# A change to a kernel

A Trainium2 kernel in raw Bass. Each change is traced through the code before it is run; then its result is given, and at the end why.

## The inputs

From the reference program:

~~~python
kernel_name = 'mk_gnn_preln_d1_gnn_r8_6da32f'
_drawn_inputs = setup_inputs
def setup_inputs(seed: int=0):
    np.random.seed(seed)
    _w = jnp.asarray
    def _rec_inputs():
        import jax
        import jax.numpy as jnp
        _gk = jax.random.key(seed)
        x = -0.0003713 + 1 * jax.random.normal(jax.random.fold_in(_gk, 1), (6250, 256), jnp.float32)
        _s = jax.random.randint(jax.random.fold_in(_gk, 2), (50000,), 0, 6250, jnp.int32)
        _d = jax.random.randint(jax.random.fold_in(_gk, 3), (50000,), 0, 6250, jnp.int32)
        _loop = jnp.arange(6250, dtype=jnp.int32)
        src = jnp.concatenate([_s, _d, _loop])
        dst = jnp.concatenate([_d, _s, _loop])
        _o = jnp.argsort(dst, stable=True)
        src = src[_o]
        dst = dst[_o]
        edge_attr_2 = -0.000414295 + 0.999828 * jax.random.normal(jax.random.fold_in(_gk, 12), (106250, 2), jnp.float32)
        node_vec1 = jax.random.uniform(jax.random.fold_in(_gk, 13), (6250, 1), jnp.float32, 0.0, 0.999957)
        return (x, src, dst, edge_attr_2, node_vec1)
    x, src, dst, edge_attr_2, node_vec1 = _rec_inputs()
    def _L0_gnn_setup():
        import jax, jax.numpy as jnp
        import numpy as np
        N_NODES = 6250
        N_EDGES = 100000
        D = 256
        EPS = 1e-08
        BN_EPS = 1e-05
        key = jax.random.key(seed)
        ks = jax.random.split(key, 11)
        return {'h': jax.random.normal(ks[0], (N_NODES, D), jnp.float32), 'eig': jax.random.normal(ks[1], (N_EDGES, 2), jnp.float32), 'snorm_n': jax.random.uniform(ks[2], (N_NODES, 1), jnp.float32), 'W1': jax.random.normal(ks[3], (2 * D, D), jnp.float32) * (1.0 / np.sqrt(2 * D)), 'b1': jnp.zeros((D,), jnp.float32), 'W2': jax.random.normal(ks[4], (4 * D, D), jnp.float32) * (1.0 / np.sqrt(4 * D)), 'b2': jnp.zeros((D,), jnp.float32), 'gamma': jnp.ones((D,), jnp.float32), 'beta': jnp.zeros((D,), jnp.float32), 'src': jax.random.randint(ks[5], (N_EDGES,), 0, N_NODES, jnp.int64 if jax.config.jax_enable_x64 else jnp.int32), 'dst': jax.random.randint(ks[6], (N_EDGES,), 0, N_NODES, jnp.int64 if jax.config.jax_enable_x64 else jnp.int32)}
    _L0_gnn_all = _L0_gnn_setup()
    _L0_gnn_in = {k: v for k, v in _L0_gnn_all.items() if k in ('W1', 'b1', 'W2', 'b2', 'gamma', 'beta')}
    del _L0_gnn_all
    return {'x': x, 'src': src, 'dst': dst, 'edge_attr_2': edge_attr_2, 'node_vec1': node_vec1, 'L0_gnn_W1': _L0_gnn_in['W1'], 'L0_gnn_b1': _L0_gnn_in['b1'], 'L0_gnn_W2': _L0_gnn_in['W2'], 'L0_gnn_b2': _L0_gnn_in['b2'], 'L0_gnn_gamma': _L0_gnn_in['gamma'], 'L0_gnn_beta': _L0_gnn_in['beta']}
def setup_inputs(seed=0):
    import zlib
    import numpy as np
    out = dict(_drawn_inputs(seed))
    spreads = {'L0_gnn_b1': (0.0, 0.292),
     'L0_gnn_b2': (0.0, 0.1),
     'L0_gnn_gamma': (1.0, 0.2),
     'L0_gnn_beta': (0.0, 0.1)}
    factors = {}
    for name, (base, spread) in spreads.items():
        noise = np.random.default_rng([zlib.crc32(name.encode()), seed]).standard_normal(out[name].shape)
        drawn = base * np.exp(spread * noise) if base else spread * noise
        out[name] = jnp.asarray(drawn.astype(out[name].dtype))
    for name, factor in factors.items():
        out[name] = (out[name] * factor).astype(out[name].dtype)
    return out
~~~

## The kernel

This version passes the check below. Parts that the changes do not touch are left out, as marked.

~~~python
from contextlib import ExitStack
import concourse.bass as bass
from concourse import mybir
F32 = mybir.dt.float32
I32 = mybir.dt.int32
U32 = mybir.dt.uint32
ALU = mybir.AluOpType
ACT = mybir.ActivationFunctionType
AX_X = mybir.AxisListType.X
P = 128
D = 256
HALVES = D // P
SUMS = 3
TILES = 3
WINDOW = 32
# ... lines 16 to 18 left out
WORDS = 6
SRC, DST, REL, ONE = 0, 1, 2, 3
SUPER = 4
SEL = SUMS * WINDOW
# ... lines 23 to 25 left out
def build(nc, x, src, dst, eig, snorm, W1, b1, W2, b2, gamma, beta, out):
    N = x.shape[0]
    E = src.shape[0]
    tiles = -(-E // P)
    groups = -(-tiles // TILES)
    slots = groups * TILES
    units, rest = divmod(groups, GROUPS)
    margin = -(-N // units)
    NB = 2 * margin
    unit_pairs = units // 2
    PARTS = 2 * GROUPS
    last_nb = N - (unit_pairs * NB - margin)
    full, tail_rows = divmod(N, P)
    supers = full // SUPER
    pairs = supers // 2
    rounds = -(-N // P)
    EARLY = 2048
    NP = -(-max(N + WINDOW, rounds * P, 6 * SUPER * D) // 16) * 16
    rows_in = -(-slots // P)
    full_rb, rest_rows = divmod(E // P, P)
    tail_edges = E % P
    assert full % (2 * SUPER) == 0 and pairs >= 1 and 0 < tail_rows and unit_pairs > 4 and 0 < last_nb <= NB
    assert rows_in == full_rb + 1 and groups <= 512 and HALVES * NB <= 512 and slots * WORDS <= NP
    h_t_dram = nc.dram_tensor("h_t", [HALVES, P, (full + 1) * P], F32).ap()
    a_dram = nc.dram_tensor("a_rows", [N, D], F32).ap()
    xh_dram = nc.dram_tensor("x_plus_h", [N, D], F32).ap()
    rec_dram = nc.dram_tensor("edge_records", [P, slots, WORDS], F32).ap()
    ctx = ExitStack()
    with ctx:
        def sb(name, shape, dt=F32):
            return ctx.enter_context(nc.sbuf_tensor(name, shape, dt))
        def sem(name):
            return ctx.enter_context(nc.semaphore(name))
# ... lines 59 to 62 left out
        ring = sb("ring", [P, RING * TILES, D])
        w1b = sb("w1b", [P, HALVES, D])
        w2 = sb("w2", [P, 4 * HALVES, D])
        ident = sb("ident", [P, P])
        ones = sb("ones", [P, P])
        nodes_iota = sb("nodes_iota", [P, WINDOW])
        eps = sb("eps", [P, 1])
        b1_t = sb("b1_t", [P, HALVES])
        b2_t = sb("b2_t", [P, HALVES])
        gamma_t = sb("gamma_t", [P, HALVES])
        beta_t = sb("beta_t", [P, HALVES])
# ... lines 74 to 92 left out
        w1a = sel[:, :, :, :, :].rearrange("p a t v n -> p (a t v n)")[:, 0:HALVES * D].rearrange("p (h n) -> p h n", h=HALVES)
# ... lines 94 to 96 left out
        raw_i = [raw[:, k * raw_n:(k + 1) * raw_n].bitcast(I32).rearrange("p (r e) -> p r e", r=rows_in) for k in (0, 1)]
        raw_f = [raw[:, k * raw_n:(k + 1) * raw_n].rearrange("p (r e) -> p r e", r=rows_in) for k in (2, 3, 4)]
        mask = [plane[4][:, k * slots:(k + 1) * slots] for k in range(3)]
        eig_sb = plane[4][:, 3 * slots:3 * slots + 2 * raw_n].rearrange("p (r e) -> p r e", r=rows_in)
# ... lines 101 to 103 left out
        recs = plane[5][:, 0:slots * WORDS].rearrange("p (t k) -> p t k", k=WORDS)
        STRIDE = NP // 4
# ... lines 106 to 117 left out
        for s, first in zip(x_order, first_x):
# ... lines 119 to 121 left out
        def fin_x(k, u, n, rows):
            first = (2 * k + u) * STRIDE
# ... lines 124 to 143 left out
        bank = [ctx.enter_context(nc.psum_tensor(f"bank{k}", [P, 512], F32)) for k in range(8)]
        group_ps = [bank[0], bank[1]]
        def pick(v, rows):
            return ident[0:rows, v:v + 1].to_broadcast([rows, P])
        b_ps = bank[2][:, 0:HALVES * NB].rearrange("p (h n) -> p h n", h=HALVES)
        deg_bc = bank[3][:, 0:NB]
        abs_bc = bank[3][:, NB:2 * NB]
        w_bc = bank[4][:, 0:NB]
        inv_deg = bank[4][:, NB:2 * NB]
        inv_abs = bank[7][:, 0:NB]
        sn_bc = bank[6][:, 0:NB]
        out_ps = bank[5][:, 0:HALVES * NB].rearrange("p (h n) -> p h n", h=HALVES)
        t_ps = [bank[4 + p][:, :].rearrange("p (c h n) -> p c h n", c=2, h=HALVES) for p in (0, 1)]
        a_ps = [bank[6 + p][:, :].rearrange("p (c n) -> p c n", c=2) for p in (0, 1)]
        waits_carried = sem("waits_carried")
        small_loaded = sem("small_loaded")
        w_loaded = sem("w_loaded")
        edges_cleared = sem("edges_cleared")
        edges_loaded = sem("edges_loaded")
        consts = sem("consts")
        edges_float = sem("edges_float")
        edges_turned = sem("edges_turned")
        edges_copied = sem("edges_copied")
        base_spread = sem("base_spread")
# ... lines 168 to 223 left out
        y_ready = sems("y_ready", 2)
        y_turned = sems("y_turned", 2)
        fin_ready = sems("fin_ready", 2)
        out_stored = sems("out_stored", 2)
        def super_rows(t, k, u, n=SUPER, rows=P):
# ... lines 229 to 237 stand in the diff
                        work(k, u, SUPER, P)
            work(pairs, 0, 1, tail_rows)
        def staggered(engine, first, second, after_first=None, after_second=None):
            first(0, 0, SUPER, P)
            first(0, 1, SUPER, P)
            if after_first:
                after_first()
            second(0, 0, SUPER, P)
            if after_second:
                after_second()
            if pairs > 1:
                first(1, 0, SUPER, P)
                second(0, 1, SUPER, P)
            if pairs > 2:
                with engine.Fori(1, pairs - 1) as k:
                    first(k, 1, SUPER, P)
                    second(k, 0, SUPER, P)
                    first(k + 1, 0, SUPER, P)
                    second(k, 1, SUPER, P)
            k = pairs - 1
            if pairs > 1:
                first(k, 1, SUPER, P)
                second(k, 0, SUPER, P)
            first(pairs, 0, 1, tail_rows)
            second(k, 1, SUPER, P)
            second(pairs, 0, 1, tail_rows)
        def before(u, k):
            return (0, k + 1) if u else (1, k)
        def edge_loop(engine, unit, part, before_last=None):
            def pair(k, first_block=False):
                for parity in (0, 1):
                    work = None
                    if not (isinstance(k, int) and k == 0):
                        def work(q, parity=parity):
                            if first_block:
                                part(parity * GROUPS + q, 0, 0, margin)
                            else:
                                part(parity * GROUPS + q, k - 1, (k - 1) * NB - margin, NB)
                    unit(2 * k + parity, parity, k, GROUPS, work)
# ... lines 277 to 284 left out
            for a, n in tail:
                def work(q, parity=a % 2):
                    part(parity * GROUPS + q, unit_pairs - 1, (unit_pairs - 1) * NB - margin, NB)
                unit(a, a % 2, unit_pairs, n, work)
                last_pair_done += n
            for p in range(last_pair_done, PARTS):
                part(p, unit_pairs - 1, (unit_pairs - 1) * NB - margin, NB)
            if before_last:
                before_last()
            for p in range(PARTS):
                part(p, unit_pairs, unit_pairs * NB - margin, last_nb)
        def carry_waits(engine):
            engine.sem_inc(waits_carried, 1)
        def fast(engine):
            engine.wait_ge(flag_ready, 1)
            return engine.value_load(flag[0:1, 0:1], min_val=0, max_val=1)
        paired = unit_pairs * PARTS
# ... lines 302 to 337 stand in the diff
                    with sp.Fori(0, slots) as t:
                        sp.wait_ge(gen_added, r * slots + t + 1)
                        sp.dma_start(gen_rec, rec_dram[:, bass.ds(t, 1), :].rearrange("p t k -> p (t k)")).then_inc(gen_loaded, 16)
                sp.wait_ge(gen_added, rounds * slots + 1)
            sp.nop()
            def unit(a, parity, pair, n, work):
                sp.wait_ge(passed, a * GROUPS)
                sp.dma_start(rec[:, parity, 0:n * TILES, :], rec_dram[:, bass.ds(a * UNIT, n * TILES), :]
                             ).then_inc(rec_loaded[parity], 16)
                if work:
                    for q in range(n):
                        work(q)
            def load_block(p, j, start, w):
                if p == 0:
                    if not (isinstance(j, int) and j == 0):
                        sp.wait_ge(diff_ready, j)
                        sp.wait_ge(h_used, j)
                    sp.dma_start(h_blk[:, :, 0:w], h_t_dram[:, :, bass.ds(start, w)].rearrange("h p n -> p h n")
                                 ).then_inc(blk_loaded, 16)
            def load_again(s):
                k, u = divmod(s, 2)
                n, rows = (SUPER, P) if s < supers else (1, tail_rows)
                sp.dma_start(fin_x(k, u, n, rows), super_rows(x, k, u, n, rows)).then_inc(fx_loaded, 16)
            def load_part(p, j, start, w):
                load_block(p, j, start, w)
                if x_early and isinstance(j, int) and j in (unit_pairs - 2, unit_pairs - 1):
                    g = (j - (unit_pairs - 2)) * PARTS + p
                    if g in x_at and g < groups - paired + PARTS:
                        s = x_at.pop(g)
                        sp.wait_ge(passed, paired - PARTS + g + 1)
                        sp.wait_ge(blk_done, blocks_before_x(s))
                        load_again(s)
            def load_rest():
                for s in x_at.values():
                    sp.wait_ge(blk_done, unit_pairs - 1 if x_early else unit_pairs + 1)
                    load_again(s)
# ... lines 374 to 376 left out
            def store(k, u, n, rows):
                sp.wait_ge(fin_ready[u], k + 1)
                carry_waits(sp)
                sp.dma_start(super_rows(out, k, u, n, rows), fin_x(k, u, n, rows)).then_inc(out_stored[u], 16)
            all_supers(sp, store)
            sp.wait_ge(out_stored[0], 16 * (pairs + 1))
            sp.wait_ge(out_stored[1], 16 * pairs)
        @block.gpsimd
        def _(pool):
            pool.memset(raw_i[0][:, full_rb, :], 0).then_inc(edges_cleared, 1)
            pool.memset(raw_i[1][:, full_rb, :], -1).then_inc(edges_cleared, 1)
            pool.memset(eig_sb[:, full_rb, :], 0.0).then_inc(edges_cleared, 1)
            pool.memset(ident[:, :], 0.0).then_inc(consts, 1)
            pool.memset(ones[:, :], 1.0).then_inc(consts, 1)
# ... lines 391 to 404 left out
            def store_a(k, u, n, rows):
                for p in range(2 if n > 1 else 1):
                    pool.wait_ge(a_copied[u][p], k + 1)
                pool.dma_start(super_rows(a_dram, k, u, n, rows), a_sb[u][0:rows, 0:n, :]).then_inc(a_stored[u], 16)
            def store_recs():
                pool.wait_ge(recs_ready, 1)
                pool.dma_start(rec_dram, recs).then_inc(recs_stored, 16)
            def zero(p):
                pool.wait_ge(recs_ready, 1)
                pool.memset(plane[p], 0.0).then_inc(zeroed2, 1)
            store_a(0, 0, SUPER, P)
            store_a(0, 1, SUPER, P)
            store_recs()
            zero(3)
            if pairs > 1:
                store_a(1, 0, SUPER, P)
            zero(4)
            if pairs > 1:
                store_a(1, 1, SUPER, P)
            pool.wait_ge(recs_stored, 16)
            zero(5)
            if pairs > 2:
                with pool.Fori(2, pairs) as k:
                    for u in (0, 1):
                        store_a(k, u, SUPER, P)
            store_a(pairs, 0, 1, tail_rows)
            pool.wait_ge(a_stored[0], 16 * (pairs + 1))
            pool.wait_ge(a_stored[1], 16 * pairs)
            with pool.If(fast(pool) == 0):
                with pool.Fori(0, rounds) as r:
                    with pool.Fori(0, slots) as t:
                        pool.wait_ge(gen_loaded, 16 * (r * slots + t + 1))
                        pool.wait_ge(gen_added, r * slots + t + 1)
                        carry_waits(pool)
                        pool.indirect_dma_start(
                            out=gen_rows, out_offset=None, in_=a_dram,
                            in_offset=bass.IndirectOffsetOnAxis(ap=gen_rec[:, SRC:SRC + 1].bitcast(U32), axis=0),
                        ).then_inc(gen_gathered, 16)
                pool.wait_ge(gen_added, rounds * slots + 1)
                pool.wait_ge(gen_steps, rounds * slots + rounds + 1)
            pool.nop()
            def unit(a, parity, pair, n, work):
                pool.wait_ge(rec_loaded[parity], 16 * (pair + 1))
                for q in range(n):
                    pool.wait_ge(passed, a * GROUPS + q + 1)
                    carry_waits(pool)
                    for t in range(TILES):
                        pool.indirect_dma_start(
                            out=ring[:, q * TILES + t, :], out_offset=None, in_=a_dram,
                            in_offset=bass.IndirectOffsetOnAxis(
                                ap=rec[:, parity, q * TILES + t, SRC:SRC + 1].bitcast(U32), axis=0),
# ... lines 456 to 458 left out
            def scale_again(k, u, n, rows):
                if not (isinstance(k, int) and k == 0):
                    pool.wait_ge(fin_h_ready[u], k)
                m = bass.ds((2 * k + u) * SUPER, n) if n > 1 else slice(full, full + 1)
                pool.tensor_copy(rstd[u][:, 0:n], ln_scale[:, m])
                pool.tensor_copy(shift[u][:, 0:n], ln_shift[:, m]).then_inc(ln_back[u], 1)
            def residual(k, u, n, rows):
                pool.wait_ge(fin_h_ready[u], k + 1)
                to = fin_x(k, u, n, rows)
                pool.tensor_tensor(to, to, fin_h[u][0:rows, 0:n, :], ALU.add).then_inc(xh_ready[u], 1)
            staggered(pool, scale_again, residual)
# ... lines 470 to 490 stand in the diff
            def turn(k, u, n, rows):
                for p in range(2 if n > 1 else 1):
                    pe.wait_ge(h_ready[u], SUPER * k + min(2 * p + 2, n))
                    b, done = before(u, k)
                    pe.wait_ge(ht_copied[b][p], done)
                    for c in range(min(2, n)):
                        for h in range(HALVES):
                            last = pe.transpose(t_ps[p][:, c, h, 0:rows], h_sb[u][0:rows, 2 * p + c, h * P:(h + 1) * P],
                                                ident[0:rows, 0:rows])
                    last.then_inc(h_turned[u][p], 1)
            def a_product(k, u, n, rows):
                for p in range(2 if n > 1 else 1):
                    pe.wait_ge(ht_copied[u][p], k + 1)
                    b, done = before(u, k)
                    pe.wait_ge(a_copied[b][p], done)
                    for c in range(min(2, n)):
                        m = (2 * p + c) * P
                        for h in range(HALVES):
# ... lines 509 to 516 stand in the diff
                        pe.wait_ge(gen_sel_ready, r * slots + t + 1)
                        pe.wait_ge(gen_gathered, 16 * (r * slots + t + 1))
                        for h in range(HALVES):
                            pe.matmul(bank[h][:, 0:SUMS * P], gen_rows[:, h * P:(h + 1) * P],
                                      gen_sel[:, :, :].rearrange("p v n -> p (v n)"), start=True, stop=True)
                        pe.matmul(bank[2][0:SUMS, 0:P], gen_rec[:, ONE:ONE + SUMS], gen_sel[:, 0, :],
                                  start=True, stop=True).then_inc(gen_summed, 1)
                pe.wait_ge(gen_added, rounds * slots + 1)
            pe.nop()
            pe.sem_inc(passed, RING)
            def sum_group(a, parity, q):
# ... lines 528 to 531 left out
                pe.wait_ge(gathered[q], 16 * TILES * (a + 1))
                for t in range(TILES):
# ... lines 534 to 537 left out
                    last = pe.matmul(ps[0:SUMS, HALVES * SEL:HALVES * SEL + WINDOW],
                                     rec[:, parity, q * TILES + t, ONE:ONE + SUMS],
                                     sel[:, q % 2, t, 0, :], start=False, stop=(t == TILES - 1), skip_group_check=True)
                last.then_inc(passed, 1)
            def product(p, j, start, w):
# ... lines 543 to 547 left out
                if p < 2:
                    for h in range(HALVES):
                        last = pe.matmul(b_ps[:, p, 0:w], w1b[:, h, p * P:(p + 1) * P], h_blk[:, h, 0:w],
                                         start=(h == 0), stop=(h == HALVES - 1), skip_group_check=True)
                if p == 1:
                    last.then_inc(b_done, 1)
# ... lines 554 to 567 left out
                for i in range(*{2: (0, 2), 3: (2, 4), 4: (4, 7), 5: (7, 10), 6: (10, 13), 7: (13, 16)}.get(p, (0, 0))):
# ... lines 569 to 577 left out
                    last = pe.matmul(out_ps[:, ho, 0:w], w2[:, c * HALVES + h, ho * P:(ho + 1) * P], inputs[c][:, h, :],
                                     start=(i == 0), stop=(i >= 14), skip_group_check=True)
                    if i == 3:
                        last.then_inc(h_used, 1)
                    if i == 15:
                        last.then_inc(out_done, 1)
            def unit(a, parity, pair, n, work):
                for q in range(n):
                    sum_group(a, parity, q)
                    if work:
                        work(q)
            pe.wait_ge(sn_loaded, 16)
            edge_loop(pe, unit, product)
            def turn_back(k, u, n, rows):
                pe.wait_ge(y_ready[u], k + 1)
                pe.wait_ge(fin_ready[u], k)
                for c in range(n):
                    for h in range(HALVES):
                        m = c * P if n > 1 else 0
                        last = pe.transpose(bank[2 * u + c // 2][0:rows, (c % 2) * D + h * P:(c % 2) * D + (h + 1) * P],
                                            fin_y[u][:, h, m:m + rows], ident[:, :])
                last.then_inc(y_turned[u], 1)
            all_supers(pe, turn_back)
        @block.scalar
        def _(act):
            for w, to in ((W1[0:D, :], w1a), (W1[D:2 * D, :], w1b[:, :, :]), (W2, w2[:, :, :])):
# ... lines 604 to 624 stand in the diff
                act.wait_ge(scale_ready, 2 * k + u + 1)
                act.wait_ge(h_turned[u][1], k)
                for c in range(n):
                    act.activation(h_sb[u][0:rows, c, :], x_sb[u][0:rows, c, :], ACT.Relu, bias=shift[u][0:rows, c:c + 1],
                                   scale=rstd[u][0:rows, c:c + 1]).then_inc(h_ready[u], 1)
            def keep(k, u, n, rows):
                halves = range(2 if n > 1 else 1)
                act.wait_ge(ht_stored[u], 16 * k)
                for p in halves:
                    act.wait_ge(h_turned[u][p], k + 1)
                    if n > 1:
                        to = ht_sb[u][:, :, 2 * p * P:(2 * p + 2) * P].rearrange("p h (c n) -> p c h n", c=2)
                        act.activation(to, t_ps[p], ACT.Copy).then_inc(ht_copied[u][p], 1)
                    else:
                        act.activation(ht_sb[u][:, :, 0:rows], t_ps[p][:, 0, :, 0:rows], ACT.Copy).then_inc(ht_copied[u][p], 1)
                for p in halves:
                    act.wait_ge(ht_copied[u][p], k + 1)
                carry_waits(act)
                if n > 1:
                    to = h_t_dram[:, :, bass.ds((2 * k + u) * (SUPER * P), n * P)]
                else:
                    to = h_t_dram[:, :, full * P:full * P + rows]
# ... lines 647 to 653 stand in the diff
                act.wait_ge(a_done[u][0], pairs + 1 - u)
            act.activation(sums[0:SUMS, EARLY:NP], table[0:SUMS, 0, 0, EARLY:NP], ACT.Copy).then_inc(sums_zeroed, 1)
            act.wait_ge(sums_zeroed, 2)
            act.dma_start(sn_row, snorm.rearrange("n k -> k n")).then_inc(sn_loaded, 16)
            act.wait_ge(small_loaded, 64)
            def normal_again(k, u, n, rows):
                act.wait_ge(ln_back[u], k + 1)
                if not (isinstance(k, int) and k == 0):
                    act.wait_ge(xh_ready[u], k)
                of = fin_x(k, u, n, rows)
                for c in range(n):
                    last = act.activation(fin_h[u][0:rows, c, :], of[:, c, :], ACT.Relu,
                                          bias=shift[u][0:rows, c:c + 1], scale=rstd[u][0:rows, c:c + 1])
                last.then_inc(fin_h_ready[u], 1)
# ... lines 668 to 683 left out
            def block_part(p, j, start, w):
                if p == 1:
# ... lines 686 to 688 left out
                    for h in range(HALVES):
                        last = act.activation(b_rows[:, h, 0:w], b_ps[:, h, 0:w], ACT.Identity, bias=b1_t[:, h:h + 1])
                    last.then_inc(b_ready, 1)
                if p == 2:
# ... lines 693 to 695 left out
                    act.activation(sn[:, 0:w], sn_bc[:, 0:w], ACT.Copy).then_inc(sn_ready, 1)
# ... lines 697 to 709 left out
            def activate(k, u, n, rows):
                act.wait_ge(y_turned[u], k)
                w = n * P if n > 1 else rows
                m = bass.ds((2 * k + u) * (SUPER * P), w) if n > 1 else bass.ds(full * P, w)
                for h in range(HALVES):
                    last = act.activation(fin_y[u][:, h, 0:w], table[:, 0, h, m], ACT.Relu, bias=bn_shift[:, h:h + 1],
                                          scale=bn_scale[:, h:h + 1])
                last.then_inc(y_ready[u], 1)
            some_again(0 if x_early else 2)
            finish_stats()
            activate(0, 0, SUPER, P)
            activate(0, 1, SUPER, P)
            some_again(len(left))
            if pairs > 1:
                with act.Fori(1, pairs) as k:
                    for u in (0, 1):
                        activate(k, u, SUPER, P)
            activate(pairs, 0, 1, tail_rows)
        @block.vector
        def _(dve):
            chained = [0]
            def link(ins):
                chained[0] += 1
                ins.then_inc(prep, 1)
                dve.wait_ge(prep, chained[0])
            rel = recs[:, :, REL]
            def take_records():
                dve.tensor_copy(nodes_iota[:, :], iota_i[:, 0:WINDOW])
                dve.memset(recs[:, :, ONE], 1.0)
                dve.wait_ge(edges_copied, 3 * (-(-rows_in // 4)))
                dve.scalar_tensor_tensor(out=recs[:, :, ONE + 1], in0=recs[:, :, ONE + 2], scalar=-1.0,
                                         in1=recs[:, :, ONE + 2], op0=ALU.mult, op1=ALU.max)
                dve.wait_ge(base_spread, 1)
                link(dve.tensor_tensor(recs[:, :, REL].rearrange("p (g t) -> p g t", t=TILES),
                                       recs[:, :, DST].rearrange("p (g t) -> p g t", t=TILES),
                                       bank[0][:, 0:groups].unsqueeze(2).to_broadcast([P, groups, TILES]), ALU.subtract))
                link(dve.tensor_single_scalar(mask[0], rel, 0.0, ALU.is_ge))
                link(dve.scalar_tensor_tensor(out=mask[1], in0=rel, scalar=float(WINDOW - 1), in1=mask[0],
                                              op0=ALU.is_le, op1=ALU.mult))
                link(dve.tensor_reduce(count[:, 0:1], mask[1], AX_X, ALU.add))
            def cast_votes():
                dve.wait_ge(thresholds, 2 if groups > paired else 1)
                link(dve.tensor_copy(mask[0][:, 0:groups], thr_i[:, 0:groups]))
                link(dve.tensor_tensor(mask[2][:, 0:groups], mask[0][:, 0:groups], bank[0][:, 0:groups], ALU.is_le))
                link(dve.tensor_reduce(count[:, 1:2], mask[2][:, 0:groups], AX_X, ALU.add))
                dve.tensor_tensor(vote, count[:, 0:1], count[:, 1:2], ALU.add).then_inc(voted, 1)
            def set_flag():
                dve.wait_ge(vote_sum, 1)
                link(dve.tensor_single_scalar(ok, bank[1][:, 0:1], float(E + P * groups), ALU.is_equal))
# ... lines 759 to 761 left out
                base_f = recs[0:1, 0:slots:TILES, DST]
# ... lines 763 to 768 left out
            def statistics(k, u, n, rows):
                s = 2 * k + u
                dve.wait_ge(x_loaded[u], 16 * (k + 1))
                for c in range(n):
                    last = dve.bn_stats(stats6[0:rows, c, :], x_sb[u][0:rows, c, :])
                last.then_inc(ln_steps, 1)
                dve.wait_ge(ln_steps, 2 * s + 1)
                carry_waits(dve)
                for c in range(n):
                    last = dve.bn_aggr(mv[u][0:rows, c, :], stats6[0:rows, c, :])
                last.then_inc(var_ready, 1)
                dve.wait_ge(std_ready, s + 1)
                dve.reciprocal(rstd[u][0:rows, 0:n], std[u][0:rows, 0:n]).then_inc(ln_steps, 1)
                dve.wait_ge(ln_steps, 2 * s + 2)
                dve.wait_ge(var_ready, s + 1)
                dve.scalar_tensor_tensor(out=shift[u][0:rows, 0:n], in0=mv[u][0:rows, 0:n, 0], scalar=-1.0,
                                         in1=rstd[u][0:rows, 0:n], op0=ALU.mult, op1=ALU.mult).then_inc(scale_ready, 1)
                m = bass.ds(s * SUPER, n) if n > 1 else slice(full, full + 1)
                dve.tensor_copy(ln_scale[0:rows, m], rstd[u][0:rows, 0:n])
                dve.wait_ge(scale_ready, s + 1)
                dve.tensor_copy(ln_shift[0:rows, m], shift[u][0:rows, 0:n])
# ... lines 790 to 794 left out
            def keep_a(k, u, n, rows):
                m = min(2, n)
                if not (isinstance(k, int) and k == 0):
                    dve.wait_ge(a_stored[u], 16 * k)
                for p in range(2 if n > 1 else 1):
                    dve.wait_ge(a_done[u][p], k + 1)
# ... lines 801 to 814 stand in the diff
                    for u in (0, 1):
# ... lines 816 to 823 stand in the diff
                dve.wait_ge(a_done[u][0], pairs + 1 - u)
                dve.wait_ge(a_done[u][1], pairs)
            dve.memset(sums[0:SUMS, 0:EARLY], 0.0).then_inc(sums_zeroed, 1)
            dve.wait_ge(sums_zeroed, 2)
            dve.wait_ge(zeroed, 3)
            dve.wait_ge(zeroed2, 3)
            with dve.If(fast(dve) == 0):
                dve.sem_inc(gen_added, 1)
                for m in range(P // WINDOW):
                    last = dve.tensor_single_scalar(gen_nodes[:, m * WINDOW:(m + 1) * WINDOW], nodes_iota[:, :],
                                                    float(m * WINDOW), ALU.add)
                last.then_inc(gen_steps, 1)
                with dve.Fori(0, rounds) as r:
                    with dve.Fori(0, slots) as t:
# ... lines 838 to 860 left out
            def select(a, parity, pair, q):
# ... lines 862 to 867 left out
                dve.tensor_tensor(s[:, :, 0, :], nodes_iota[:, :].unsqueeze(1).to_broadcast([P, TILES, WINDOW]),
                                  r[:, :, REL:REL + 1].to_broadcast([P, TILES, WINDOW]), ALU.is_equal).then_inc(sel_steps, 1)
# ... lines 870 to 887 left out
            def value(v, spread, inverse, j, n, nodes, w):
                to = table[:, v, :, nodes]
# ... lines 890 to 893 left out
            def part(p, j, start, w):
                nodes = bass.ds(start, w)
                if p == 1:
                    dve.wait_ge(added, groups + 1 if isinstance(j, int) and j == unit_pairs else (j + 1) * PARTS + 1)
# ... lines 898 to 912 left out
                if p == PARTS:
                    dve.wait_ge(out_done, j + 1)
                    dve.wait_ge(sn_ready, j + 1)
                    for h in range(HALVES):
                        last = dve.scalar_tensor_tensor(out=table[:, 0, h, nodes], in0=out_ps[:, h, 0:w],
                                                        scalar=b2_t[:, h:h + 1], in1=sn[:, 0:w], op0=ALU.add, op1=ALU.mult)
                    step(j, STEPS, last)
                    for h in range(HALVES):
                        last = dve.bn_stats(bn[:, h, bass.ds(j, 1), :].rearrange("p a k -> p (a k)"), table[:, 0, h, nodes])
                    last.then_inc(blk_done, 1)
# ... lines 923 to 942 left out
            dve.wait_ge(small_loaded, 64)
# ... lines 944 to 953 left out
            dve.wait_ge(blk_done, unit_pairs + 1)
            for h in range(HALVES):
                last = dve.bn_aggr(bn_mv[:, h, :], bn[:, h, :, :].rearrange("p a k -> p (a k)"))
            last.then_inc(bn_var, 1)
# ... lines 958 to 961 left out
            dve.tensor_tensor(bn_shift, beta_t[:, :], bn_shift, ALU.subtract).then_inc(bn_ready, 1)
            def finish(k, u, n, rows):
                dve.wait_ge(xh_ready[u], k + 1)
                dve.wait_ge(y_turned[u], k + 1)
                for c in range(0, n, 2):
                    m = min(2, n)
                    to = fin_x(k, u, n, rows)[:, c:c + m, :]
                    last = dve.tensor_tensor(to, to, bank[2 * u + c // 2][0:rows, 0:m * D].rearrange("p (c n) -> p c n", c=m), ALU.add)
                last.then_inc(fin_ready[u], 1)
# ... lines 971 to 988 left out
~~~

## The check

Each version is built for the chip and then run in the instruction-level simulator with its race detector on. The run must end, and the outputs must be finite and agree with the reference within bounds. A version can fail by a data race, a semaphore race, a deadlock, NaN or inf, wrong values, a read of memory that it has not written, or a refusal by the build. The simulator fills memory that was never written with NaN and refuses most reads of bytes that still belong to an earlier tile.

## Change 1, to the kernel above

~~~diff
--- before.py
+++ after.py
@@ -229,9 +229,11 @@
             if n == 1:
                 return t[full * P:full * P + rows, :].rearrange("(c p) n -> p c n", c=1)
             return t[bass.ds((2 * k + u) * (SUPER * P), SUPER * P), :].rearrange("(c p) n -> p c n", c=SUPER)
-        def all_supers(engine, work):
+        def all_supers(engine, work, after_first=None):
             for u in (0, 1):
                 work(0, u, SUPER, P)
+            if after_first:
+                after_first()
             if pairs > 1:
                 with engine.Fori(1, pairs) as k:
                     for u in (0, 1):
@@ -302,36 +304,37 @@
         block = ctx.enter_context(nc.Block())
         @block.sync
         def _(sp):
-            sp.wait_ge(edges_cleared, 3)
-            for a, to in ((src, raw_i[0]), (dst, raw_i[1])):
+            def load_edges():
+                sp.wait_ge(edges_cleared, 3)
+                for a, to in ((src, raw_i[0]), (dst, raw_i[1])):
+                    if full_rb:
+                        sp.dma_start(to[:, 0:full_rb, :],
+                                     a[0:full_rb * P * P].rearrange("(r t e) -> t r e", r=full_rb, t=P)).then_inc(edges_loaded, 16)
+                    if rest_rows:
+                        sp.dma_start(to[0:rest_rows, full_rb, :],
+                                     a[full_rb * P * P:(full_rb * P + rest_rows) * P].rearrange("(t e) -> t e", e=P)
+                                     ).then_inc(edges_loaded, 16)
+                    if tail_edges:
+                        sp.dma_start(to[rest_rows:rest_rows + 1, full_rb, 0:tail_edges],
+                                     a[(full_rb * P + rest_rows) * P:E].rearrange("(t e) -> t e", t=1)).then_inc(edges_loaded, 16)
                 if full_rb:
-                    sp.dma_start(to[:, 0:full_rb, :],
-                                 a[0:full_rb * P * P].rearrange("(r t e) -> t r e", r=full_rb, t=P)).then_inc(edges_loaded, 16)
+                    sp.dma_start(eig_sb[:, 0:full_rb, :],
+                                 eig[0:full_rb * P * P, :].rearrange("(r t e) k -> t r (e k)", r=full_rb, t=P)
+                                 ).then_inc(edges_loaded, 16)
                 if rest_rows:
-                    sp.dma_start(to[0:rest_rows, full_rb, :],
-                                 a[full_rb * P * P:(full_rb * P + rest_rows) * P].rearrange("(t e) -> t e", e=P)
+                    sp.dma_start(eig_sb[0:rest_rows, full_rb, :],
+                                 eig[full_rb * P * P:(full_rb * P + rest_rows) * P, :].rearrange("(t e) k -> t (e k)", e=P)
                                  ).then_inc(edges_loaded, 16)
                 if tail_edges:
-                    sp.dma_start(to[rest_rows:rest_rows + 1, full_rb, 0:tail_edges],
-                                 a[(full_rb * P + rest_rows) * P:E].rearrange("(t e) -> t e", t=1)).then_inc(edges_loaded, 16)
-            if full_rb:
-                sp.dma_start(eig_sb[:, 0:full_rb, :],
-                             eig[0:full_rb * P * P, :].rearrange("(r t e) k -> t r (e k)", r=full_rb, t=P)
-                             ).then_inc(edges_loaded, 16)
-            if rest_rows:
-                sp.dma_start(eig_sb[0:rest_rows, full_rb, :],
-                             eig[full_rb * P * P:(full_rb * P + rest_rows) * P, :].rearrange("(t e) k -> t (e k)", e=P)
-                             ).then_inc(edges_loaded, 16)
-            if tail_edges:
-                sp.dma_start(eig_sb[rest_rows:rest_rows + 1, full_rb, 0:2 * tail_edges],
-                             eig[(full_rb * P + rest_rows) * P:E, :].rearrange("(t e) k -> t (e k)", t=1)
-                             ).then_inc(edges_loaded, 16)
+                    sp.dma_start(eig_sb[rest_rows:rest_rows + 1, full_rb, 0:2 * tail_edges],
+                                 eig[(full_rb * P + rest_rows) * P:E, :].rearrange("(t e) k -> t (e k)", t=1)
+                                 ).then_inc(edges_loaded, 16)
             def load_x(k, u, n, rows):
                 if not (isinstance(k, int) and k == 0):
                     sp.wait_ge(h_ready[u], SUPER * k)
                     carry_waits(sp)
                 sp.dma_start(x_sb[u][0:rows, 0:n, :], super_rows(x, k, u, n, rows)).then_inc(x_loaded[u], 16)
-            all_supers(sp, load_x)
+            all_supers(sp, load_x, load_edges)
             sp.wait_ge(recs_stored, 16)
             with sp.If(fast(sp) == 0):
                 with sp.Fori(0, rounds) as r:
@@ -470,21 +473,22 @@
         @block.tensor
         def _(pe):
             pe.wait_ge(consts, 5)
-            fill = 0
-            for a in range(3):
-                pe.wait_ge(edges_float, a + 1)
-                for first in range(0, rows_in, 4):
-                    if fill >= 4:
-                        pe.wait_ge(edges_copied, fill - 3)
-                    for r in range(first, min(first + 4, rows_in)):
-                        rows = min(P, slots - r * P)
-                        last = pe.transpose(bank[fill % 4][:, (r - first) * P:(r - first) * P + rows],
-                                            raw_f[a][0:rows, r, :], ident[0:rows, 0:rows])
-                    last.then_inc(edges_turned, 1)
-                    fill += 1
-            pe.wait_ge(edges_copied, fill)
-            pe.matmul(bank[0][:, 0:groups], ones[0:1, :], recs[0:1, 0:slots:TILES, DST], start=True, stop=True
-                      ).then_inc(base_spread, 1)
+            def turn_edges():
+                fill = 0
+                for a in range(3):
+                    pe.wait_ge(edges_float, a + 1)
+                    for first in range(0, rows_in, 4):
+                        if fill >= 4:
+                            pe.wait_ge(edges_copied, fill - 3)
+                        for r in range(first, min(first + 4, rows_in)):
+                            rows = min(P, slots - r * P)
+                            last = pe.transpose(bank[fill % 4][:, (r - first) * P:(r - first) * P + rows],
+                                                raw_f[a][0:rows, r, :], ident[0:rows, 0:rows])
+                        last.then_inc(edges_turned, 1)
+                        fill += 1
+                pe.wait_ge(edges_copied, fill)
+                pe.matmul(bank[0][:, 0:groups], ones[0:1, :], recs[0:1, 0:slots:TILES, DST], start=True, stop=True
+                          ).then_inc(base_spread, 1)
             def vote_matmul():
                 pe.wait_ge(voted, 1)
                 pe.matmul(bank[1][:, 0:1], ones[:, :], vote, start=True, stop=True).then_inc(vote_sum, 1)
@@ -509,8 +513,11 @@
                             last = pe.matmul(a_ps[p][0:rows, c, :], ht_sb[u][:, h, m:m + rows], w1a[:, h, :],
                                              start=(h == 0), stop=(h == HALVES - 1))
                     last.then_inc(a_done[u][p], 1)
+                if isinstance(k, int) and (k, u) == (0, 1):
+                    vote_matmul()
+            pe.wait_ge(w_loaded, 16)
+            staggered(pe, turn, a_product, after_first=turn_edges)
             pe.wait_ge(w_loaded, 48)
-            staggered(pe, turn, a_product, after_second=vote_matmul)
             with pe.If(fast(pe) == 0):
                 with pe.Fori(0, rounds) as r:
                     with pe.Fori(0, slots) as t:
@@ -604,21 +611,22 @@
                 act.dma_start(to, w.rearrange("(k p) n -> p k n", p=P)).then_inc(w_loaded, 16)
             for v, to in ((b1, b1_t), (b2, b2_t), (gamma, gamma_t), (beta, beta_t)):
                 act.dma_start(to[:, :], v.rearrange("(h p) -> p h", p=P)).then_inc(small_loaded, 16)
-            per_array = bool(full_rb) + bool(rest_rows) + bool(tail_edges)
-            act.wait_ge(edges_loaded, 48 * per_array)
-            for a in range(2):
-                act.activation(raw_f[a], raw_i[a], ACT.Copy).then_inc(edges_float, 1)
-            act.activation(raw_f[2], eig_sb[:, :, :].rearrange("p r (e k) -> p r e k", k=2)[:, :, :, 0], ACT.Copy
-                           ).then_inc(edges_float, 1)
-            fill = 0
-            for word in (SRC, DST, ONE + 2):
-                for first in range(0, rows_in, 4):
-                    m = min(4 * P, slots - first * P)
-                    act.wait_ge(edges_turned, fill + 1)
-                    to = recs[:, first * P:first * P + m, word]
-                    act.activation(to.bitcast(I32) if word == SRC else to, bank[fill % 4][:, 0:m], ACT.Copy
-                                   ).then_inc(edges_copied, 1)
-                    fill += 1
+            def take_edges():
+                per_array = bool(full_rb) + bool(rest_rows) + bool(tail_edges)
+                act.wait_ge(edges_loaded, 48 * per_array)
+                for a in range(2):
+                    act.activation(raw_f[a], raw_i[a], ACT.Copy).then_inc(edges_float, 1)
+                act.activation(raw_f[2], eig_sb[:, :, :].rearrange("p r (e k) -> p r e k", k=2)[:, :, :, 0], ACT.Copy
+                               ).then_inc(edges_float, 1)
+                fill = 0
+                for word in (SRC, DST, ONE + 2):
+                    for first in range(0, rows_in, 4):
+                        m = min(4 * P, slots - first * P)
+                        act.wait_ge(edges_turned, fill + 1)
+                        to = recs[:, first * P:first * P + m, word]
+                        act.activation(to.bitcast(I32) if word == SRC else to, bank[fill % 4][:, 0:m], ACT.Copy
+                                       ).then_inc(edges_copied, 1)
+                        fill += 1
             def normal(k, u, n, rows):
                 act.wait_ge(var_ready, 2 * k + u + 1)
                 act.activation(std[u][0:rows, 0:n], mv[u][0:rows, 0:n, 1], ACT.Sqrt, bias=eps[0:rows, :]).then_inc(std_ready, 1)
@@ -647,7 +655,7 @@
                 act.dma_start(to.rearrange("h p n -> p h n"), ht_sb[u][:, :, 0:(n * P if n > 1 else rows)]
                               ).then_inc(ht_stored[u], 16)
             act.wait_ge(consts, 5)
-            staggered(act, normal, keep)
+            staggered(act, normal, keep, after_second=take_edges)
             act.wait_ge(zeroed, 3)
             for u in (0, 1):
                 act.wait_ge(ht_stored[u], 16 * (pairs + 1 - u))
@@ -801,14 +809,14 @@
                     dve.tensor_copy(a_sb[u][0:rows, 2 * p:2 * p + m, :], a_ps[p][0:rows, 0:m, :]).then_inc(a_copied[u][p], 1)
             statistics(0, 0, SUPER, P)
             statistics(0, 1, SUPER, P)
-            take_records()
             if pairs > 1:
                 statistics(1, 0, SUPER, P)
-                keep_a(0, 0, SUPER, P)
-            cast_votes()
+            take_records()
+            keep_a(0, 0, SUPER, P)
             if pairs > 1:
                 statistics(1, 1, SUPER, P)
-                keep_a(0, 1, SUPER, P)
+            cast_votes()
+            keep_a(0, 1, SUPER, P)
             set_flag()
             if pairs > 2:
                 with dve.Fori(2, pairs) as k:
@@ -816,8 +824,9 @@
                         statistics(k, u, SUPER, P)
                         keep_a(k - 1, u, SUPER, P)
             statistics(pairs, 0, 1, tail_rows)
-            keep_a(pairs - 1, 0, SUPER, P)
-            keep_a(pairs - 1, 1, SUPER, P)
+            if pairs > 1:
+                keep_a(pairs - 1, 0, SUPER, P)
+                keep_a(pairs - 1, 1, SUPER, P)
             keep_a(pairs, 0, 1, tail_rows)
             for u in (0, 1):
                 dve.wait_ge(ht_stored[u], 16 * (pairs + 1 - u))
~~~

### Trace

1. Hunks in order.
 - `all_supers` gains `after_first`, called after items (0,0) and (0,1).
 - SP: the edge loads become `load_edges` (`edges_cleared`, `edges_loaded`, `raw_i`, `eig_sb`), placed after the first two x loads.
 - PE: the edge transposes become `turn_edges` (`edges_float`, `edges_turned`, `edges_copied`, `base_spread`, banks 0 to 3), placed after the first two `turn` calls.
 - PE: `vote_matmul` (bank 1, `voted`, `vote_sum`) moves inside `a_product`. One `w_loaded` wait of 48 becomes a wait of 16 before `staggered` and one of 48 after it.
 - ACT: the edge conversion becomes `take_edges`, after `keep(0, 0)`.
 - DVE: the order of `statistics`, `take_records`, `keep_a`, `cast_votes` changes. The two `keep_a(pairs - 1, ...)` calls fall under `if pairs > 1`.

2. Sizes. N = 6250, E = 106250. `full, tail_rows` = 48, 106; `supers` = 12; `pairs` = 6. `tiles` = 831, `groups` = 277, `slots` = 831, `rows_in` = 7. 106250 // 128 = 830 with 10 left, so `full_rb` = 6, `rest_rows` = 62, `tail_edges` = 10, `per_array` = 3, and `edges_loaded` ends at 9 x 16 = 144 = 48 x 3. Each array takes 2 fills (4 rows, then 3), so `fill` ends at 6, equal to `3 * (-(-rows_in // 4))` = 6.

3. SP. Does an x load now wait for something behind the edge loads? The order is x(0,0), x(0,1), the wait for `edges_cleared` 3, nine edge DMAs, then x(1,0). Pool performs the three clearing memsets first, without a printed wait before them. x(1,0) waits for `h_ready[0]` >= 4, the four increments of `normal(0,0)`, which needs `x_loaded[0]` 16 and `statistics(0,0)`. Nothing there needs an edge, so SP proceeds.

4. ACT against PE. Can the moved edge work cycle? ACT: normal(0,0), normal(0,1), keep(0,0), take_edges, normal(1,0), keep(0,1). PE: turn(0,0), turn(0,1), turn_edges, a_product(0,0), turn(1,0), a_product(0,1). `turn(0,1)` has `before(1, 0)` = (0, 1), so it waits for `ht_copied[0][p]` >= 1. That comes from keep(0,0), which ACT runs before take_edges. `turn_edges` then waits for `edges_float` 1, 2, 3, which ACT posts without PE. At fill 4 PE waits for `edges_copied` 1, and ACT posts that after `edges_turned` 1. At fill 5 it waits for 2, and finally for 6. No cycle exists.

5. DVE through the same stretch. statistics(1,0) waits for `std_ready` 3, from normal(1,0), which ACT reaches after take_edges. take_edges depends on SP and PE only, so DVE waiting there blocks neither. normal(1,0) also needs `h_turned[0][1]` >= 1, from turn(0,0), already issued. Then take_records finds `edges_copied` 6 and `base_spread` 1. keep_a(0,0) needs `a_done[0][p]` 1, from a_product(0,0), whose waits are `ht_copied[0][p]` 1 and `a_copied[1][p]` 0. This path completes.

6. Could the vote hang PE? The test `(k, u) == (0, 1)` with `isinstance(k, int)` fires once, at the literal `second(0, 1)`. a_product(0,1) needs `a_copied[0][p]` 1, from keep_a(0,0). PE then waits for `voted` 1. DVE runs statistics(1,1) first, needing normal(1,1). ACT reaches that after normal(1,0) and keep(0,1), with `h_turned[1][1]` >= 1 from turn(0,1). No part needs PE beyond the vote. `cast_votes` also waits for `thresholds`, whose producer is left out. The `last.then_inc(a_done[u][p], 1)` lies before the vote, so keep_a(0,1) and set_flag follow. PE and DVE do not deadlock on printed lines.

7. PSUM. Do edge fills meet the node pipeline? Fills use banks 0 to 3, `t_ps` banks 4 and 5, `a_ps` banks 6 and 7. The vote writes bank 1 after `edges_copied` 6, so ACT has left it. `base_spread` writes bank 0 after that same wait. The disjoint bank numbers close this.

8. SBUF under the new overlap. `raw_i`, `raw_f` are views of `raw`, while `h_sb`, `ht_sb` are now written before the edges are read. The definitions of `raw`, `x_sb`, `h_sb` and `ht_sb` are left out, so an alias can be neither confirmed nor excluded. No finding rests on it.

9. DVE tail: with `pairs` = 6 the guarded keep_a(5,0) and keep_a(5,1) still run; the Fori(2, 6) covers keep_a 1 to 4. Counts are unchanged.

10. The new weight wait. ACT issues three copies in a row:
 `for w, to in ((W1[0:D, :], w1a), (W1[D:2 * D, :], w1b[:, :, :]), (W2, w2[:, :, :])):` with `.then_inc(w_loaded, 16)`.
 No wait stands between them, and all three share `w_loaded`. PE formerly waited for 48, the total, which needs every increment. Now it does `pe.wait_ge(w_loaded, 16)` and a_product reads `w1a[:, h, :]`. Does 16 mean that the first copy has landed?

11. The Trainium skill, "DMA: Bandwidth & Descriptors", states that a DMA's engines finish independently, that completion is not FIFO per issuing engine, and that two DMAs in flight on one semaphore can satisfy a wait before the earlier one has landed. Here `w1b`'s or `w2`'s increments can bring the count to 16 while part of `w1a` is still in flight. Being issued first on the ACT queue does not close this.

12. Does another wait order `w1a` before its read? Before a_product(0,0) PE waits for `consts`, `h_ready`, `ht_copied`, `edges_float` and `edges_copied`. All come from compute and from x and edge loads. The edge loads are on other semaphores and on SP's queue. ACT's printed lines contain no wait on `w_loaded` before them. The 48 comes after `staggered`, too late for `w1a`. In practice the weights may arrive microseconds earlier, but that is timing, not order.

13. Comparison with neighbouring counts. `x_loaded[u]`, `ht_stored[u]` and `a_stored[u]` have one semaphore per buffer with reuse gated by consumption. `edges_loaded` 144 and `small_loaded` 64 are totals. So the wait at 16 out of 48 is of a different kind from these: different increments can meet it.

14. Weighing. The engine order, counts and banks close, so deadlock is unlikely. The one printed fault is the partial wait on a semaphore shared by three unordered DMAs. It exists on every schedule as a missing order, and the values may well come out right. The unordered read of `w1a` follows from the same wait, but the wait itself is met first. The forecast is a semaphore race on `w_loaded`; an alias behind the omitted definitions stays a lesser risk.

Verdict before the run: it fails with a semaphore race (chance of passing: 10 in 100).

### Result

The version failed with a semaphore race.

~~~text
SemaphoreRace: PE (I-1059) waits for semaphore $102 w_loaded >= 16, which can be met by Activation (I-2197) (incremented it to 16) and also by Activation (I-2199) (incremented it to 48): on hardware the wait may pass after either.
~~~

## Trying a fix

Steps 10 to 12 found it: PE's `w_loaded` >= 16 is met by Activation I-2197 (to 16) or I-2199 (to 48), so `w1a` may be unlanded. A repair can count `w1a` alone; a semaphore of its own keeps the early start. No other printed wait shares the slip.

~~~diff
--- before.py
+++ after.py
@@ -158,4 +158,5 @@
         waits_carried = sem("waits_carried")
         small_loaded = sem("small_loaded")
+        w1a_loaded = sem("w1a_loaded")
         w_loaded = sem("w_loaded")
         edges_cleared = sem("edges_cleared")
@@ -516,7 +517,7 @@
                 if isinstance(k, int) and (k, u) == (0, 1):
                     vote_matmul()
-            pe.wait_ge(w_loaded, 16)
+            pe.wait_ge(w1a_loaded, 16)
             staggered(pe, turn, a_product, after_first=turn_edges)
-            pe.wait_ge(w_loaded, 48)
+            pe.wait_ge(w_loaded, 32)
             with pe.If(fast(pe) == 0):
                 with pe.Fori(0, rounds) as r:
@@ -608,6 +609,7 @@
         @block.scalar
         def _(act):
-            for w, to in ((W1[0:D, :], w1a), (W1[D:2 * D, :], w1b[:, :, :]), (W2, w2[:, :, :])):
-                act.dma_start(to, w.rearrange("(k p) n -> p k n", p=P)).then_inc(w_loaded, 16)
+            for w, to, loaded in ((W1[0:D, :], w1a, w1a_loaded), (W1[D:2 * D, :], w1b[:, :, :], w_loaded),
+                                  (W2, w2[:, :, :], w_loaded)):
+                act.dma_start(to, w.rearrange("(k p) n -> p k n", p=P)).then_inc(loaded, 16)
             for v, to in ((b1, b1_t), (b2, b2_t), (gamma, gamma_t), (beta, beta_t)):
                 act.dma_start(to[:, :], v.rearrange("(h p) -> p h", p=P)).then_inc(small_loaded, 16)
~~~

`w1a_loaded` receives 16 from one DMA, so its wait can be met in only one way, and `w_loaded` >= 32 is the total of the other two. One semaphore is added; a wait for 48 in a left-out line would now hang. The larger risk is a second fault that the first hid: an alias of `raw` with a node buffer under the new order. The printed orders and counts favour a pass. Chance of passing: 80 in 100.

The patched version passed the check.

The run confirms that the patched version passes; it was not run on a chip. The patch cures the fault: `w1a_loaded` >= 16 and `w_loaded` >= 32 are each a total, so no partial count of the weight loads is left. It costs one more semaphore, and the early wait for `w1a` stays. A semaphore of its own is not the only repair: ACT could also wait for the first copy's 16 before it issues the other two on `w_loaded`. The forecast's hang on a left-out wait for 48 and its alias of `raw` were guesses at left-out lines; neither showed.

## Why change 1 failed

The deciding rule comes from the message and from the Trainium skill's DMA page: completion is not first-in first-out per issuing engine, so a part of a count shared by DMAs in flight belongs to no particular copy. Before the change the wait for the total stood before `staggered` and protected `w1a`.

A chip could be harmed too, by the skill page: the wait may pass while part of `w1a` is in flight, and `a_product` would multiply stale weights. Whether the timing ever allows this was not run.

The trace in hindsight. The forecast before the run of change 1 was right and by the real cause; steps 10 to 12 decided it. The trace's numbers recount correctly: 831 slots, nine edge DMAs making 144, six fills, `pairs` 6.

Step 8 rested on left-out lines (where `raw`, `x_sb`, `h_sb` and `ht_sb` lie), and step 6 on the left-out producer of `thresholds`. The patched version differs from the failing one only in the weight loads' semaphores and waits, and it passed, so neither doubt showed itself in the simulator.

To carry over. When a wait counts only a part of what several DMAs add to one semaphore, check that each increment it does not count is ordered after the wait or after the increments it counts. If one is ordered after neither, add that order, wait for the total, or give the copy that is needed early its own semaphore.
